# Moving the per-tile copies of the aggregated sums and counts from VectorE to ScalarE, and reading the one-hot comparison window from PSUM

A Trainium2 kernel in raw Bass, reviewed for correctness before it was run.

## The reference

~~~python
import numpy as np
import jax
import jax.numpy as jnp
def _softmax(x, axis=-1):
    return jax.nn.softmax(x, axis=axis)
def _gelu(x):
    return jax.nn.gelu(x, approximate=True)
def _silu(x):
    return jax.nn.silu(x)
def _sigmoid(x):
    return jax.nn.sigmoid(x)
def _layernorm(x, axis=-1, eps=1e-05):
    m = jnp.mean(x, axis=axis, keepdims=True)
    v = jnp.var(x, axis=axis, keepdims=True)
    return (x - m) / jnp.sqrt(v + eps)
def _scatter_add(tgt, idx, src, axis=0):
    return tgt.at[idx].add(src)
def _segment_sum(src, seg, n):
    return jax.ops.segment_sum(src, seg, n)
kernel_name = 'mk_gnn_preln_d1_gnn_r8_69c336'
def setup_inputs(seed: int=0):
    np.random.seed(seed)
    _w = jnp.asarray
    def _rec_inputs():
        import jax
        import jax.numpy as jnp
        _gk = jax.random.key(seed)
        x = -0.0003713 + 1 * jax.random.normal(jax.random.fold_in(_gk, 1), (12500, 128), jnp.float32)
        _s = jax.random.randint(jax.random.fold_in(_gk, 2), (100000,), 0, 12500, jnp.int32)
        _d = jax.random.randint(jax.random.fold_in(_gk, 3), (100000,), 0, 12500, jnp.int32)
        _loop = jnp.arange(12500, dtype=jnp.int32)
        src = jnp.concatenate([_s, _d, _loop])
        dst = jnp.concatenate([_d, _s, _loop])
        _o = jnp.argsort(dst, stable=True)
        src = src[_o]
        dst = dst[_o]
        return (x, src, dst)
    x, src, dst = _rec_inputs()
    def _L0_gnn_setup():
        import jax, jax.numpy as jnp
        import numpy as np
        N = 12500
        E = 100000
        IN = 128
        OUT = 128
        def layer_norm(x, g, b, eps=1e-05):
            m = x.mean(-1, keepdims=True)
            v = jnp.mean((x - m) ** 2, axis=-1, keepdims=True)
            return (x - m) * jax.lax.rsqrt(v + eps) * g + b
        key = jax.random.key(seed)
        ks = jax.random.split(key, 8)
        s = 1.0 / np.sqrt(IN)
        x = jax.random.normal(ks[0], (N, IN), jnp.float32)
        edge_index = jax.random.randint(ks[1], (2, E), 0, N)
        batch = jnp.zeros((N,), jnp.int32)
        W1a = jax.random.normal(ks[2], (IN, IN), jnp.float32) * s
        W1b = jax.random.normal(ks[3], (IN, IN), jnp.float32) * s
        ln1_g = jnp.ones((IN,), jnp.float32)
        ln1_b = jnp.zeros((IN,), jnp.float32)
        ln2_g = jnp.ones((IN,), jnp.float32)
        ln2_b = jnp.zeros((IN,), jnp.float32)
        w = jnp.ones((IN,), jnp.float32)
        W2a = jax.random.normal(ks[4], (IN, 2 * IN), jnp.float32) * (1.0 / np.sqrt(2 * IN))
        W2b = jax.random.normal(ks[5], (OUT, IN), jnp.float32) * s
        return {'x': x, 'edge_index': edge_index, 'batch': batch, 'W1a': W1a, 'W1b': W1b, 'ln1_g': ln1_g, 'ln1_b': ln1_b, 'w': w, 'ln2_g': ln2_g, 'ln2_b': ln2_b, 'W2a': W2a, 'W2b': W2b}
    _L0_gnn_all = _L0_gnn_setup()
    _L0_gnn_in = {k: v for k, v in _L0_gnn_all.items() if k in ('W1a', 'W1b', 'ln1_g', 'ln1_b', 'w', 'ln2_g', 'ln2_b', 'W2a', 'W2b')}
    del _L0_gnn_all
    return {'x': x, 'src': src, 'dst': dst, 'L0_gnn_W1a': _L0_gnn_in['W1a'], 'L0_gnn_W1b': _L0_gnn_in['W1b'], 'L0_gnn_ln1_g': _L0_gnn_in['ln1_g'], 'L0_gnn_ln1_b': _L0_gnn_in['ln1_b'], 'L0_gnn_w': _L0_gnn_in['w'], 'L0_gnn_ln2_g': _L0_gnn_in['ln2_g'], 'L0_gnn_ln2_b': _L0_gnn_in['ln2_b'], 'L0_gnn_W2a': _L0_gnn_in['W2a'], 'L0_gnn_W2b': _L0_gnn_in['W2b']}
def reference(x, src, dst, L0_gnn_W1a, L0_gnn_W1b, L0_gnn_ln1_g, L0_gnn_ln1_b, L0_gnn_w, L0_gnn_ln2_g, L0_gnn_ln2_b, L0_gnn_W2a, L0_gnn_W2b):
    import jax
    import jax.numpy as jnp
    def _L0_gnn_ref(x, edge_index, batch, W1a, W1b, ln1_g, ln1_b, w, ln2_g, ln2_b, W2a, W2b):
        import jax, jax.numpy as jnp
        import numpy as np
        N = 12500
        E = 100000
        IN = 128
        OUT = 128
        def layer_norm(x, g, b, eps=1e-05):
            m = x.mean(-1, keepdims=True)
            v = jnp.mean((x - m) ** 2, axis=-1, keepdims=True)
            return (x - m) * jax.lax.rsqrt(v + eps) * g + b
        n = x.shape[0]
        row, col = (edge_index[0], edge_index[1])
        msg = x[row]
        msg = jax.nn.relu(msg @ W1a.T) @ W1b.T
        sums = jax.ops.segment_sum(msg, col, num_segments=n)
        cnt = jax.ops.segment_sum(jnp.ones((msg.shape[0], 1), msg.dtype), col, num_segments=n)
        agg = sums / jnp.maximum(cnt, 1.0)
        agg = layer_norm(agg, ln1_g, ln1_b)
        fx = layer_norm(x + (x - agg) * w, ln2_g, ln2_b)
        out = jnp.concatenate([fx, agg], axis=1)
        return jax.nn.relu(out @ W2a.T) @ W2b.T
    edge_index = jnp.stack([src, dst])
    batch0 = jnp.zeros((12500,), jnp.int32)
    h = jnp.maximum(_layernorm(x, axis=-1), 0.0)
    x = x + _L0_gnn_ref(h, edge_index, batch0, L0_gnn_W1a, L0_gnn_W1b, L0_gnn_ln1_g, L0_gnn_ln1_b, L0_gnn_w, L0_gnn_ln2_g, L0_gnn_ln2_b, L0_gnn_W2a, L0_gnn_W2b)
    return x
_drawn_inputs = setup_inputs
def setup_inputs(seed=0):
    import zlib
    import numpy as np
    out = dict(_drawn_inputs(seed))
    spreads = {'L0_gnn_ln1_g': (1.0, 0.2),
     'L0_gnn_ln1_b': (0.0, 0.1),
     'L0_gnn_w': (1.0, 0.2),
     'L0_gnn_ln2_g': (1.0, 0.2),
     'L0_gnn_ln2_b': (0.0, 0.1)}
    factors = {}
    for name, (base, spread) in spreads.items():
        noise = np.random.default_rng([zlib.crc32(name.encode()), seed]).standard_normal(out[name].shape)
        drawn = base * np.exp(spread * noise) if base else spread * noise
        out[name] = jnp.asarray(drawn.astype(out[name].dtype))
    for name, factor in factors.items():
        out[name] = (out[name] * factor).astype(out[name].dtype)
    return out
~~~

## The kernel before

This version passed the check below.

Parts that the change does not touch are left out, as marked.

~~~python
from contextlib import ExitStack
import concourse.bass as bass
from concourse import mybir
F32 = mybir.dt.float32
I32 = mybir.dt.int32
ALU = mybir.AluOpType
ACT = mybir.ActivationFunctionType
AX = mybir.AxisListType
ds = bass.ds
P = 128
EPS = 1e-5
WIN = 64
BATCH = 7
CHUNKS = ((0, 6), (6, 6), (12, 5))
def gnn_kernel(nc, x, src, dst, W1a, W1b, ln1_g, ln1_b, w, ln2_g, ln2_b, W2a, W2b, out):
    N, D = x.shape
    E, = src.shape
    NT = -(-N // P)
    NPAD = NT * P
    LAST = N - (NT - 1) * P
    ET = -(-E // P)
    TPG = sum(n for _, n in CHUNKS)
    NG = -(-ET // TPG)
    NC = len(CHUNKS)
    EB = -(-ET // P)
    NB = NT // BATCH
    FULL = E // P
    TAIL = E - FULL * P
    LASTK = ET - (NG - 1) * TPG
    RAW = TPG - 1
    NR = NG - 1
    NR0 = 9
    ACC = max(NPAD, N + WIN)
# ... lines 34 to 37 left out
    table = nc.dram_tensor("messages", [NPAD, D], F32, kind="Internal").ap()
    with ExitStack() as ctx:
        def sb(name, shape, dt=F32):
            return ctx.enter_context(nc.sbuf_tensor(name, shape, dt))
        def sem(name):
            return ctx.enter_context(nc.semaphore(name))
# ... lines 44 to 77 left out
        ones = sb("ones", [P, P])
        win = sb("win", [P, WIN])
        eps = sb("eps", [P, 1])
        w_nat = early(acc, 5 * EB * P, 5, P)
        w_T = sb("w_T", [P, 5, P])
        vec = sb("vec", [P, 5])
# ... lines 84 to 99 left out
        hT = sb("hT", [P, 2, P])
        sum_now = sb("sum_now", [P, 2, P])
        cnt_now = sb("cnt_now", [1, 2, P])
        st2 = sb("st2", [P, 2, 6])
        mv2 = sb("mv2", [P, 2, 2])
# ... lines 105 to 117 left out
        drow = e_h[0:1, :].bitcast(I32)
        gT = e_hT
        ps = ctx.enter_context(nc.psum_tensor("ps", [P, 8, 512], F32))
        flat = ps[:, :, :].rearrange("p b c -> p (b c)")
        psT = [flat[:, 0:BATCH * P], flat[:, 1024:1024 + BATCH * P]]
        psR = [flat[:, 2048:2048 + BATCH * P], flat[:, 3072:3072 + BATCH * P]]
        psS = [ps[:, q, 0:NC * WIN] for q in range(2)]
        psC = [ps[0:1, q, 256:256 + NC * WIN] for q in range(2)]
        pEh, pEr = ps[:, 2, 0:P], ps[:, 2, 128:256]
        pSum, pY, pOut = ([ps[:, bank, a:a + P] for bank in (3, 4, 0, 2)] for a in (0, 128, 256))
        pCnt = [ps[:, bank, 384:385] for bank in (3, 4, 0, 2)]
        pH, pZ1, pZ2, pHid = ([ps[:, bank, a:a + P] for bank in (5, 6, 5, 7)] for a in (0, 128, 256, 384))
        def bank(t, q):
            return q + 2 if late(t) else q
        src_pad, dst_pad, x_pad = sem("src_pad"), sem("dst_pad"), sem("x_pad")
        src_in, dst_in = sem("src_in"), sem("dst_in")
        w_in, vec_in = sem("w_in"), sem("vec_in")
        ident_zero, consts = sem("ident_zero"), sem("consts")
        src_cast, dst_cast = sem("src_cast"), sem("dst_cast")
        src_turned, dst_turned = sem("src_turned"), sem("dst_turned")
        idx_set, dst_set = sem("idx_set"), sem("dst_set")
        base_sent = sem("base_sent")
        prep = sem("prep")
        bad_set, bad_summed, flag_set = sem("bad_set"), sem("bad_summed"), sem("flag_set")
        w_turned, w_set = sem("w_turned"), sem("w_set")
        vec_set, diag_set = sem("vec_set"), sem("diag_set")
        acc_zero = sem("acc_zero")
        x_in = [sem("x_in0"), sem("x_in1")]
        m_stats, m_joined, m_var, m_std, m_rstd, m_norm = (sem(n) for n in ("m_stats", "m_joined", "m_var", "m_std", "m_rstd", "m_norm"))
        m_h, m_hT, m_hTs, m_r, m_relu = (sem(n) for n in ("m_h", "m_hT", "m_hTs", "m_r", "m_relu"))
        r_out = [sem("r_out0"), sem("r_out1")]
        idx_ready = sem("idx_ready")
        got = [[sem(f"got{q}_{k}") for k in range(TPG)] for q in range(2)]
        gathers_begun = sem("gathers_begun")
        hot_made = sem("hot_made")
        hot_ready = sem("hot_ready")
        group_used = sem("group_used")
        sums_done, cnts_done = sem("sums_done"), sem("cnts_done")
        xn_in = [sem("xn_in0"), sem("xn_in1")]
        first_in, x_src_in, x_last_in = sem("first_in"), sem("x_src_in"), sem("x_last_in")
        e_var, e_std, e_rstd, e_norm, e_hs, e_turned, e_copied, e_made, e_msg = (
            sem(n) for n in ("e_var", "e_std", "e_rstd", "e_norm", "e_hs", "e_turned", "e_copied", "e_made", "e_msg"))
        u_h, u_hT, u_hTs = sem("u_h"), sem("u_hT"), sem("u_hTs")
        u_sums = sem("u_sums")
        u_raw, u_small, u_var, u_std, u_scale, u_z1, u_z1T, u_aT, u_y = (
            sem(n) for n in ("u_raw", "u_small", "u_var", "u_std", "u_scale", "u_z1", "u_z1T", "u_aT", "u_y"))
        u_var2, u_std2, u_scale2, u_z2, u_z2T, u_fT, u_hid, u_hids, u_o, u_res = (
            sem(n) for n in ("u_var2", "u_std2", "u_scale2", "u_z2", "u_z2T", "u_fT", "u_hid", "u_hids", "u_o", "u_res"))
        res_out = [sem("res_out0"), sem("res_out1")]
        g_idx, g_row, g_got, g_turned, g_copied, g_sum, g_cnt = (
            sem(n) for n in ("g_idx", "g_row", "g_got", "g_turned", "g_copied", "g_sum", "g_cnt"))
        vectors = (ln1_g, ln1_b, w, ln2_g, ln2_b)
        weights = (W1a, W1b, W2b, W2a[:, 0:D], W2a[:, D:2 * D])
# ... lines 171 to 173 left out
        def _(sp):
            sp.dma_start(idx_first[:, :], src[0:NR0 * TPG * P].rearrange("(g k p) -> p g k", k=TPG, p=P)[:, :, RAW],
                         allow_slow_non_contiguous=True).then_inc(first_in, 16)
            def load_edges(a, raw, pad, came):
# ... lines 178 to 205 left out
            AHEAD = 4
# ... lines 207 to 225 left out
            def load_tile(t, q):
                sp.dma_start(xn[:, q, :], x[ds(t * P, P), :]).then_inc(xn_in[q], 16)
            def store_tile(t, q, last=False):
                rows = LAST if last else P
                sp.wait_ge(u_res, t + 1)
                sp.dma_start(out[ds(t * P, rows), :], res[0:rows, q, :]).then_inc(res_out[q], 16)
            sp.wait_ge(flag_set, 1)
            flag = sp.value_load(flag_i[0:1, 0:1], min_val=0, max_val=1)
            with sp.If(flag != 0):
                sp.dma_start(drow[:, :], dst[0:P].rearrange("(o e) -> o e", o=1)).then_inc(g_row, 16)
                with sp.Fori(1, FULL) as j:
                    sp.wait_ge(g_sum, j)
                    sp.dma_start(drow[:, :], dst[ds(j * P, P)].rearrange("(o e) -> o e", o=1)).then_inc(g_row, 16)
                sp.wait_ge(g_sum, FULL)
                sp.dma_start(drow[:, 0:TAIL], dst[FULL * P:E].rearrange("(o e) -> o e", o=1)).then_inc(g_row, 16)
            load_tile(0, 0)
# ... lines 242 to 308 left out
        def _(pe):
            pe.wait_ge(consts, 5)
            pe.wait_ge(src_cast, 1)
            def turn_edges(f, turned):
                for b in range(EB):
                    last = nc.tensor.transpose(flat[:, b * P:(b + 1) * P], f[:, b, :], ident[:, :])
                last.then_inc(turned, 1)
            turn_edges(src_f, src_turned)
            pe.wait_ge(w_in, 16 * len(weights))
            for k in range(len(weights)):
                last = nc.tensor.transpose(flat[:, 2048 + k * P:2048 + (k + 1) * P], w_nat[:, k, :], ident[:, :])
            last.then_inc(w_turned, 1)
            pe.wait_ge(idx_set, 1)
            pe.wait_ge(w_set, 1)
            def turn_h(i, q):
# ... lines 324 to 327 left out
                for k in range(BATCH):
                    last = nc.tensor.transpose(psT[q][:, k * P:(k + 1) * P], hb[:, q, k, :], ident[:, :])
                last.then_inc(m_hT, 1)
            def multiply_h(i, q):
                b = 2 * i + q
# ... lines 333 to 335 left out
                for k in range(BATCH):
                    last = nc.tensor.matmul(psR[q][:, k * P:(k + 1) * P], hTb[:, q, k * P:(k + 1) * P], W1aT,
                                            start=True, stop=True)
                last.then_inc(m_r, 1)
            for q in range(2):
                turn_h(0, q)
# ... lines 342 to 350 left out
            for c, (first, _) in enumerate(CHUNKS):
                last = nc.tensor.matmul(ps[:, 6, c * NG:(c + 1) * NG], ones[0:1, :],
                                        key[0:1, first:NG * TPG:TPG], start=True, stop=True)
            last.then_inc(base_sent, 1)
            pe.wait_ge(bad_set, 1)
            nc.tensor.matmul(ps[0:1, 7, 0:1], ones[:, 0:1], bad[:, 3:4], start=True, stop=True).then_inc(bad_summed, 1)
            pe.wait_ge(diag_set, 2)
            pe.wait_ge(flag_set, 1)
            def sums(t, q):
                pe.wait_ge(u_sums, 2 * t + 2)
                nc.tensor.matmul(pSum[bank(t, q)], sum_now[:, q, :], W1bT, start=True, stop=True)
                nc.tensor.matmul(pCnt[bank(t, q)], cnt_now[:, q, :], ones[0:1, 0:1], start=True, stop=True).then_inc(u_raw, 1)
            def turn_node_h(t, q):
                pe.wait_ge(u_h, t + 1)
# ... lines 365 to 391 left out
            raw_steps = {12: turn_raw, 15: multiply_raw}
            def group(i, q, first=False, nodes=1, tiles=TPG, plan=None):
                g = 2 * i + q
                pe.wait_ge(hot_ready, g + 1)
                if not first:
                    pe.wait_ge(sums_done, NC * (g - 1))
                    pe.wait_ge(cnts_done, NC * (g - 1))
                for c, (k0, n) in enumerate(CHUNKS):
                    for k in range(k0, min(k0 + n, tiles)):
# ... lines 401 to 434 left out
            with pe.Else():
                def turn_tile(j, first):
                    pe.wait_ge(g_got, 16 * (j + 1))
                    if not first:
                        pe.wait_ge(g_copied, j)
                    nc.tensor.transpose(ps[:, 0, 0:P], gat[:, 0, 0, :], ident[:, :]).then_inc(g_turned, 1)
                turn_tile(0, True)
                with pe.Fori(1, ET) as j:
# ... lines 443 to 451 left out
        def _(act):
            act.wait_ge(consts, 5)
            def std(i, q):
                b = 2 * i + q
                act.wait_ge(m_var, b + 1)
                nc.scalar.activation(sd1[:, q, :], var1[:, q, :], ACT.Sqrt, bias=eps[:, 0:1]).then_inc(m_std, 1)
            def normalise(i, q):
                b = 2 * i + q
                act.wait_ge(m_norm, b + 1)
                if not (isinstance(i, int) and b < 2):
                    act.wait_ge(m_hT, b - 1)
                for k in range(BATCH):
                    t = b * BATCH + k
                    last = nc.scalar.activation(hb[:, q, k, :], cnt_rows[:, ds(t * D, D)], ACT.Relu,
                                                scale=rs_all[:, ds(t, 1)], bias=nm_all[:, ds(t, 1)])
                last.then_inc(m_h, 1)
            def relu(i, q):
                b = 2 * i + q
                act.wait_ge(m_r, b + 1)
                if not (isinstance(i, int) and b < 2):
                    act.wait_ge(r_out[q], 16 * i)
                nc.scalar.activation(rb[:, q, :, :].rearrange("p t d -> p (t d)"), psR[q], ACT.Relu).then_inc(m_relu, 1)
            std(0, 0)
# ... lines 475 to 478 left out
            for q in range(2):
                normalise(1, q)
                std(1 + q, 1 - q)
                relu(0, q)
            with act.Fori(2, NB // 2 - 1) as i:
                for q in range(2):
                    normalise(i, q)
                    std(i + q, 1 - q)
                    relu(i - 1, q)
            i = NB // 2 - 1
            normalise(i, 0)
            std(i, 1)
            relu(i - 1, 0)
            normalise(i, 1)
            relu(i - 1, 1)
            relu(i, 0)
            relu(i, 1)
            def node_h(t, q, i):
                if late(t):
                    act.wait_ge(x_last_in, 32)
                else:
                    act.wait_ge(xn_in[q], 16 * (i + 1))
                nc.scalar.activation(hn[:, q, :], x_of(t, q), ACT.Relu, scale=rs_all[:, ds(t, 1)],
                                     bias=nm_all[:, ds(t, 1)]).then_inc(u_h, 1)
            def keep_node_h(t, q, i):
                act.wait_ge(u_hT, t + 1)
                nc.scalar.copy(hT[:, q, :], pH[bank(t, q)]).then_inc(u_hTs, 1)
            def std_sum(t, q, i):
                act.wait_ge(u_small, 3 * t + 3)
                nc.scalar.activation(small[:, q, 3:4], small[:, q, 2:3], ACT.Sqrt).then_inc(u_std, 1)
            def scale_agg(t, q, i):
                act.wait_ge(u_z1T, t + 1)
                nc.scalar.activation(aT[:, q, :], pZ1[bank(t, q)], ACT.Identity, scale=vec[:, 0:1],
                                     bias=vec[:, 1:2]).then_inc(u_aT, 1)
            def std_mix(t, q, i):
                act.wait_ge(u_var2, t + 1)
                nc.scalar.activation(small[:, q, 5:6], mv3[:, q, 1:2], ACT.Sqrt, bias=eps[:, 0:1]).then_inc(u_std2, 1)
            def scale_fx(t, q, i):
                act.wait_ge(u_z2T, t + 1)
                nc.scalar.activation(fT[:, q, :], pZ2[bank(t, q)], ACT.Identity, scale=vec[:, 3:4],
                                     bias=vec[:, 4:5]).then_inc(u_fT, 1)
            def relu_hidden(t, q, i):
                act.wait_ge(u_hid, t + 1)
                nc.scalar.activation(hid[:, q, :], pHid[bank(t, q)], ACT.Relu).then_inc(u_hids, 1)
            def raw_std(g):
                act.wait_ge(e_var, g + 1)
                nc.scalar.activation(e_sc[:, 0:1], e_mv[:, 1:2], ACT.Sqrt, bias=eps[:, 0:1]).then_inc(e_std, 1)
            def raw_h(g):
                act.wait_ge(e_norm, g + 1)
                nc.scalar.activation(e_h[:, :], x_src[:, ds(g, 1), :].rearrange("p o d -> p (o d)"), ACT.Relu,
                                     scale=e_sc[:, 1:2], bias=e_sc[:, 2:3]).then_inc(e_hs, 1)
            def raw_keep(g):
                act.wait_ge(e_turned, g + 1)
                nc.scalar.copy(e_hT[:, :], pEh).then_inc(e_copied, 1)
            def raw_relu(g, q, first):
                act.wait_ge(e_made, g + 1)
                if not first:
                    act.wait_ge(group_used, g - 1)
                nc.scalar.activation(gat[:, q, RAW, :], pEr, ACT.Relu).then_inc(e_msg, 1)
            update = (node_h, std_sum, keep_node_h, scale_agg, std_mix, scale_fx, relu_hidden)
            def group(i, q, nodes=1, raws=1):
                g = 2 * i + q
                node = (g - 3, 1 - q, i - 2 + q)
                if nodes:
                    for f in update:
                        f(*node)
                if raws:
                    raw_std(g + 1)
                    raw_h(g + 1)
                    raw_keep(g + 1)
                    raw_relu(g + 1, 1 - q, False)
            act.wait_ge(vec_in, 16 * len(vectors))
            act.wait_ge(flag_set, 1)
            flag = act.value_load(flag_i[0:1, 0:1], min_val=0, max_val=1)
            with act.If(flag == 0):
                raw_std(0)
                raw_h(0)
                raw_keep(0)
                raw_relu(0, 0, True)
                raw_std(1)
                raw_h(1)
                raw_keep(1)
                raw_relu(1, 1, True)
                group(0, 1, nodes=0)
                group(1, 0, nodes=0)
                group(1, 1)
                with act.Fori(2, NG // 2 - 1) as i:
                    for q in range(2):
                        group(i, q)
                group(NG // 2 - 1, 0, raws=0)
                n4, n3, n2, n1 = ((NT - n, n % 2, (NT - n) // 2) for n in (4, 3, 2, 1))
                for f, n in ((node_h, n4), (std_sum, n4), (keep_node_h, n4), (scale_agg, n4),
                             (node_h, n3), (std_mix, n4), (keep_node_h, n3), (scale_fx, n4), (std_sum, n3),
                             (scale_agg, n3), (relu_hidden, n4), (node_h, n2), (node_h, n1), (keep_node_h, n2),
                             (std_mix, n3), (std_sum, n2), (keep_node_h, n1), (std_sum, n1), (scale_fx, n3),
                             (scale_agg, n2), (relu_hidden, n3), (scale_agg, n1), (std_mix, n2), (std_mix, n1),
                             (scale_fx, n2), (scale_fx, n1), (relu_hidden, n2), (relu_hidden, n1)):
                    f(*n)
            with act.Else():
                with act.Fori(0, NT // 2 - 1) as i:
                    for q in range(2):
                        for f in update:
                            f(2 * i + q, q, i)
                for q in range(2):
                    for f in update:
                        f(NT - 2 + q, q, NT // 2 - 1)
        @block.vector
        def _(dve):
            nc.vector.memset(ones[:, :], 1.0).then_inc(consts, 1)
            nc.vector.memset(eps[:, :], EPS).then_inc(consts, 1)
            nc.vector.memset(dst_raw[:, EB - 1, :], N).then_inc(dst_pad, 1)
            nc.vector.memset(idx[:, EB * P:], 0)
            nc.vector.memset(key[:, EB * P:NG * TPG], float(N))
            nc.vector.memset(key[:, NG * TPG:], 0.0)
            dve.wait_ge(src_in, 48)
            nc.vector.tensor_copy(src_f[:, :, :], src_raw[:, :, :]).then_inc(src_cast, 1)
# ... lines 595 to 599 left out
            def find_keys():
# ... lines 601 to 603 left out
                nc.vector.tensor_copy(base_b[:, :, :].rearrange("p g c -> p c g"),
                                      ps[:, 6, 0:NC * NG].rearrange("p (c g) -> p c g", c=NC)).then_inc(prep, 1)
                dve.wait_ge(prep, 1)
                dve.wait_ge(dst_set, 1)
                nc.vector.tensor_copy(base_i[:, :], base_b[0:1, :, :].rearrange("p g c -> p (g c)")).then_inc(prep, 1)
                by_group = key[:, 0:NG * TPG].rearrange("p (g k) -> p g k", k=TPG)
                for c, (k0, n) in enumerate(CHUNKS):
                    nc.vector.tensor_tensor(by_group[:, :, k0:k0 + n], by_group[:, :, k0:k0 + n],
                                            base_b[:, :, c:c + 1].broadcast_to([P, NG, n]), ALU.subtract).then_inc(prep, 1)
                nc.vector.tensor_tensor(slack[:, :, :], base_b[:, :, :],
                                        least[:, :].unsqueeze(2).broadcast_to([P, NG, NC]), ALU.subtract).then_inc(prep, 1)
                dve.wait_ge(prep, 6)
                nc.vector.tensor_reduce(bad[:, 0:1], key[:, 0:NG * TPG], AX.X, ALU.max).then_inc(prep, 1)
                nc.vector.tensor_reduce(bad[:, 1:2], key[:, 0:NG * TPG], AX.X, ALU.min).then_inc(prep, 1)
                nc.vector.tensor_reduce(bad[:, 2:3], slack[:, :, :], AX.XY, ALU.min).then_inc(prep, 1)
                dve.wait_ge(prep, 9)
                nc.vector.tensor_scalar(bad[:, 3:4], bad[:, 0:1], float(WIN), None, ALU.is_ge).then_inc(prep, 1)
                for m in (1, 2):
                    dve.wait_ge(prep, 9 + m)
                    last = nc.vector.scalar_tensor_tensor(out=bad[:, 3:4], in0=bad[:, m:m + 1], scalar=0.0,
                                                          in1=bad[:, 3:4], op0=ALU.is_lt, op1=ALU.add)
                    last.then_inc(prep if m == 1 else bad_set, 1)
                dve.wait_ge(bad_summed, 1)
                nc.vector.tensor_scalar(flag_i[:, :], ps[0:1, 7, 0:1], 1.0, None, ALU.min).then_inc(flag_set, 1)
            def set_diagonals():
                dve.wait_ge(vec_in, 16 * len(vectors))
                dve.wait_ge(consts, 5)
                nc.vector.tensor_scalar(vec2[:, 0:1], vec[:, 2:3], 1.0, None, ALU.add).then_inc(vec_set, 1)
                nc.vector.tensor_scalar(vec2[:, 1:2], vec[:, 2:3], -1.0, None, ALU.mult).then_inc(vec_set, 1)
                dve.wait_ge(vec_set, 2)
                nc.vector.tensor_scalar(diag_h[:, :], ident[:, :], vec2[:, 0:1], None, ALU.mult).then_inc(diag_set, 1)
                nc.vector.tensor_scalar(diag_a[:, :], ident[:, :], vec2[:, 1:2], None, ALU.mult).then_inc(diag_set, 1)
            def spreads(i, q, extra=0):
                b = 2 * i + q
                dve.wait_ge(x_in[q], 16 * (i + 1) + extra)
                for k in range(BATCH):
                    last = nc.vector.bn_stats(st1[:, q, k, :], cnt_rows[:, ds((b * BATCH + k) * D, D)])
                last.then_inc(m_stats, 1)
                dve.wait_ge(m_stats, b + 1)
                ev, od = st1[:, q, :, 0:3], st1[:, q, :, 3:6]
# ... lines 644 to 652 left out
            def scales(i, q):
                b = 2 * i + q
                dve.wait_ge(m_std, b + 1)
                nc.vector.reciprocal(rs_all[:, ds(b * BATCH, BATCH)], sd1[:, q, :]).then_inc(m_rstd, 1)
                dve.wait_ge(m_rstd, b + 1)
                nc.vector.scalar_tensor_tensor(out=nm_all[:, ds(b * BATCH, BATCH)], in0=mean2[:, q, :], scalar=-0.5,
                                               in1=rs_all[:, ds(b * BATCH, BATCH)],
                                               op0=ALU.mult, op1=ALU.mult).then_inc(m_norm, 1)
            def keep_h(i, q):
# ... lines 662 to 687 left out
            set_diagonals()
            find_keys()
            def ready_indices(i, q, first=False):
                g = 2 * i + q
                if not first:
                    dve.wait_ge(group_used, g - 1)
                nc.vector.tensor_copy(idx_now[:, q, :], idx[:, ds(g * TPG, TPG)]).then_inc(idx_ready, 1)
            def ready_hot(i, q):
                g = 2 * i + q
                nc.vector.tensor_tensor(hot[:, q, :, :], win[:, :].unsqueeze(1).broadcast_to([P, TPG, WIN]),
                                        key[:, ds(g * TPG, TPG)].unsqueeze(2).broadcast_to([P, TPG, WIN]),
                                        ALU.is_equal).then_inc(hot_made, 1)
            def ready_counts(i, q):
                dve.wait_ge(hot_made, 2 * i + q + 1)
                for c, (k0, n) in enumerate(CHUNKS):
                    last = nc.vector.tensor_reduce(hot_sum[:, q, c, :], hot[:, q, k0:k0 + n, :].rearrange("p k w -> p w k"),
                                                   AX.X, ALU.add)
                last.then_inc(hot_ready, 1)
            def ready_group(i, q, first):
                ready_indices(i, q, first)
                ready_hot(i, q)
                ready_counts(i, q)
            def load_bases(i, q, chunks=NC):
                return [dve.value_load(base_i[0:1, ds((2 * i + q) * NC + c, 1)], min_val=0, max_val=N)
                        for c in range(chunks)]
            def add_group(i, q, bases):
                g = 2 * i + q
                dve.wait_ge(group_used, g + 1)
                for c, at in enumerate(bases):
                    dve.wait_ge(sums_done, g * NC + c)
                    nc.vector.tensor_tensor(acc[:, ds(at, WIN)], acc[:, ds(at, WIN)],
                                            psS[q][:, c * WIN:(c + 1) * WIN], ALU.add).then_inc(sums_done, 1)
                    dve.wait_ge(cnts_done, g * NC + c)
                    nc.vector.tensor_tensor(cnt[:, ds(at, WIN)], cnt[:, ds(at, WIN)],
                                            psC[q][:, c * WIN:(c + 1) * WIN], ALU.add).then_inc(cnts_done, 1)
            def raw_stats(g):
                nc.vector.bn_stats(e_st[:, :], x_src[:, ds(g, 1), :].rearrange("p o d -> p (o d)"))
                dve.drain()
                nc.vector.bn_aggr(e_mv[:, :], e_st[:, :]).then_inc(e_var, 1)
                dve.wait_ge(e_std, g + 1)
                nc.vector.reciprocal(e_sc[:, 1:2], e_sc[:, 0:1]).then_inc(e_rstd, 1)
                dve.wait_ge(e_var, g + 1)
                dve.wait_ge(e_rstd, g + 1)
                nc.vector.scalar_tensor_tensor(out=e_sc[:, 2:3], in0=e_mv[:, 0:1], scalar=-1.0, in1=e_sc[:, 1:2],
                                               op0=ALU.mult, op1=ALU.mult).then_inc(e_norm, 1)
            def take_sums(t, q, i):
                nc.vector.tensor_copy(sum_now[:, q, :], acc[:, ds(t * P, P)]).then_inc(u_sums, 1)
                nc.vector.tensor_copy(cnt_now[:, q, :], cnt[:, ds(t * P, P)]).then_inc(u_sums, 1)
            def agg_stats(t, q, i):
                dve.wait_ge(u_raw, t + 1)
                nc.vector.bn_stats(st2[:, q, :], pSum[bank(t, q)])
                nc.vector.tensor_scalar(small[:, q, 0:1], pCnt[bank(t, q)], 1.0, None, ALU.max).then_inc(u_small, 1)
                dve.wait_ge(u_small, 3 * t + 1)
                nc.vector.scalar_tensor_tensor(out=small[:, q, 1:2], in0=small[:, q, 0:1], scalar=EPS,
                                               in1=small[:, q, 0:1], op0=ALU.mult, op1=ALU.mult).then_inc(u_small, 1)
                dve.drain()
                nc.vector.bn_aggr(mv2[:, q, :], st2[:, q, :]).then_inc(u_var, 1)
                dve.wait_ge(u_small, 3 * t + 2)
                dve.wait_ge(u_var, t + 1)
                nc.vector.tensor_tensor(small[:, q, 2:3], small[:, q, 1:2], mv2[:, q, 1:2], ALU.add).then_inc(u_small, 1)
            def agg_norm(t, q, i):
                dve.wait_ge(u_std, t + 1)
                nc.vector.reciprocal(small[:, q, 4:5], small[:, q, 3:4]).then_inc(u_scale, 1)
                dve.wait_ge(u_scale, t + 1)
                nc.vector.tensor_scalar(z1[:, q, :], pSum[bank(t, q)], mv2[:, q, 0:1], small[:, q, 4:5],
                                        ALU.subtract, ALU.mult).then_inc(u_z1, 1)
            def mix_stats(t, q, i):
                dve.wait_ge(u_y, t + 1)
                nc.vector.bn_stats(st3[:, q, :], pY[bank(t, q)])
                dve.drain()
                nc.vector.bn_aggr(mv3[:, q, :], st3[:, q, :]).then_inc(u_var2, 1)
            def mix_norm(t, q, i):
                dve.wait_ge(u_std2, t + 1)
                nc.vector.reciprocal(small[:, q, 6:7], small[:, q, 5:6]).then_inc(u_scale2, 1)
                dve.wait_ge(u_scale2, t + 1)
                dve.wait_ge(u_var2, t + 1)
                nc.vector.tensor_scalar(z2[:, q, :], pY[bank(t, q)], mv3[:, q, 0:1], small[:, q, 6:7],
                                        ALU.subtract, ALU.mult).then_inc(u_z2, 1)
            def residual(t, q, i):
                dve.wait_ge(u_o, t + 1)
                if late(t):
                    dve.wait_ge(x_last_in, 32)
                    dve.wait_ge(res_out[q], 16 * i)
                else:
                    dve.wait_ge(xn_in[q], 16 * (i + 1))
                nc.vector.tensor_tensor(res[:, q, :], pOut[bank(t, q)], x_of(t, q), ALU.add).then_inc(u_res, 1)
            update = (take_sums, agg_stats, agg_norm, mix_stats, mix_norm, residual)
            dve.wait_ge(flag_set, 1)
            flag = dve.value_load(flag_i[0:1, 0:1], min_val=0, max_val=1)
            for q in range(2):
                dve.wait_ge(r_out[q], 16 * (NB // 2))
            with dve.If(flag == 0):
                ready_group(0, 0, True)
                ready_group(0, 1, True)
                nc.vector.memset(acc[:, :], 0.0).then_inc(acc_zero, 1)
                dve.wait_ge(x_src_in, 16 * NR)
                raw_stats(0)
                raw_stats(1)
                nc.vector.memset(cnt[:, :], 0.0).then_inc(acc_zero, 1)
                dve.wait_ge(acc_zero, 2)
                add_group(0, 0, load_bases(0, 0))
                ready_group(1, 0, False)
                raw_stats(2)
                add_group(0, 1, load_bases(0, 1))
                ready_group(1, 1, False)
                raw_stats(3)
                dve.wait_ge(sums_done, NC * 2)
                dve.wait_ge(cnts_done, NC * 2)
                take_sums(0, 0, 0)
                def body(i, q):
                    g = 2 * i + q
                    node = (g - 3, 1 - q, i - 2 + q)
                    bases = load_bases(i - 1 + q, 1 - q)
                    ready_indices(i + q, 1 - q)
                    agg_stats(*node)
                    agg_norm(*node)
                    ready_hot(i + q, 1 - q)
                    mix_stats(*node)
                    mix_norm(*node)
                    if not (isinstance(g, int) and g + 1 >= NR):
                        raw_stats(g + 1)
                    add_group(i - 1 + q, 1 - q, bases)
                    ready_counts(i + q, 1 - q)
                    residual(*node)
                    dve.wait_ge(sums_done, NC * g)
                    dve.wait_ge(cnts_done, NC * g)
                    take_sums(g - 2, q, i - 1)
                body(1, 1)
                with dve.Fori(2, NG // 2 - 1) as i:
                    for q in range(2):
                        body(i, q)
                body(NG // 2 - 1, 0)
                n4, n3, n2, n1 = ((NT - n, n % 2, (NT - n) // 2) for n in (4, 3, 2, 1))
                chunks = sum(k0 < LASTK for k0, _ in CHUNKS)
                agg_stats(*n4)
                bases = load_bases(NG // 2 - 1, 0)
                agg_norm(*n4)
                add_group(NG // 2 - 1, 0, bases)
                dve.wait_ge(sums_done, NC * (NG - 1))
                dve.wait_ge(cnts_done, NC * (NG - 1))
                take_sums(*n3)
                mix_stats(*n4)
                bases = load_bases(NG // 2 - 1, 1, chunks)
                mix_norm(*n4)
                agg_stats(*n3)
                agg_norm(*n3)
                add_group(NG // 2 - 1, 1, bases)
                last = NC * (NG - 1) + chunks
                dve.wait_ge(sums_done, last)
                dve.wait_ge(cnts_done, last)
                take_sums(*n2)
                take_sums(*n1)
                residual(*n4)
                mix_stats(*n3)
                agg_stats(*n2)
                mix_norm(*n3)
                agg_stats(*n1)
                agg_norm(*n2)
                agg_norm(*n1)
                mix_stats(*n2)
                residual(*n3)
                mix_norm(*n2)
                mix_stats(*n1)
                mix_norm(*n1)
                residual(*n2)
                residual(*n1)
            with dve.Else():
                nc.vector.memset(acc[:, :], 0.0).then_inc(acc_zero, 1)
                nc.vector.memset(cnt[:, :], 0.0).then_inc(acc_zero, 1)
                dve.wait_ge(acc_zero, 2)
                def add_edges(j, n):
                    dve.wait_ge(g_row, 16 * (j + 1))
                    dve.wait_ge(g_turned, j + 1)
                    nc.vector.tensor_copy(gT[:, :], ps[:, 0, 0:P]).then_inc(g_copied, 1)
                    dve.drain()
                    with dve.Fori(0, n) as e:
                        at = dve.value_load(drow[0:1, ds(e, 1)], min_val=0, max_val=N - 1)
                        nc.vector.tensor_tensor(acc[:, ds(at, 1)], acc[:, ds(at, 1)], gT[:, ds(e, 1)], ALU.add)
                        nc.vector.tensor_tensor(cnt[:, ds(at, 1)], cnt[:, ds(at, 1)], ones[0:1, 0:1], ALU.add)
                        dve.drain()
                    dve.drain().then_inc(g_sum, 1)
                with dve.Fori(0, FULL) as j:
                    nc.vector.tensor_copy(idx_now[:, 0, 0:1], idx[:, ds(j, 1)]).then_inc(g_idx, 1)
                    add_edges(j, P)
                nc.vector.tensor_copy(idx_now[:, 0, 0:1], idx[:, FULL:FULL + 1]).then_inc(g_idx, 1)
                add_edges(FULL, TAIL)
                dve.wait_ge(g_sum, ET)
                with dve.Fori(0, NT // 2 - 1) as i:
                    for q in range(2):
                        for f in update:
                            f(2 * i + q, q, i)
                for q in range(2):
                    for f in update:
                        f(NT - 2 + q, q, NT // 2 - 1)
_INS = ['x', 'src', 'dst', 'L0_gnn_W1a', 'L0_gnn_W1b', 'L0_gnn_ln1_g', 'L0_gnn_ln1_b', 'L0_gnn_w', 'L0_gnn_ln2_g',
        'L0_gnn_ln2_b', 'L0_gnn_W2a', 'L0_gnn_W2b']
def kernel(**inputs):
# ... lines 885 to 890 left out
    for name in _INS:
        a = _np.ascontiguousarray(inputs[name])
        arrays[f"in_{name}_dram"] = a
        args.append(nc.dram_tensor(f"in_{name}_dram", a.shape, _mybir.dt.from_np(a.dtype), kind="ExternalInput").ap())
    out = nc.dram_tensor("out_0_dram", inputs['x'].shape, _mybir.dt.float32, kind="ExternalOutput").ap()
# ... lines 896 to 899 left out
~~~

## The change

The change takes work off VectorE in the pipelined edge-and-node loop. The copies of a node tile's sums and counts into `sum_now` and `cnt_now` move to ScalarE, which waits on `sums_done` and `cnts_done` between two of its raw-message steps. The constant window that the one-hot compare reads is copied once into a spare corner of PSUM bank 7, so that `ready_hot` has only one SBUF input and no longer contends with GpSimd's SBUF reads. Arithmetic, tile order and semaphore totals are meant to stay the same.

~~~diff
--- before.py
+++ after.py
@@ -123,8 +123,9 @@
         psR = [flat[:, 2048:2048 + BATCH * P], flat[:, 3072:3072 + BATCH * P]]
         psS = [ps[:, q, 0:NC * WIN] for q in range(2)]
         psC = [ps[0:1, q, 256:256 + NC * WIN] for q in range(2)]
         pEh, pEr = ps[:, 2, 0:P], ps[:, 2, 128:256]
+        pWin = ps[:, 7, 512 - WIN:512]
         pSum, pY, pOut = ([ps[:, bank, a:a + P] for bank in (3, 4, 0, 2)] for a in (0, 128, 256))
         pCnt = [ps[:, bank, 384:385] for bank in (3, 4, 0, 2)]
         pH, pZ1, pZ2, pHid = ([ps[:, bank, a:a + P] for bank in (5, 6, 5, 7)] for a in (0, 128, 256, 384))
         def bank(t, q):
@@ -137,8 +138,9 @@
         src_turned, dst_turned = sem("src_turned"), sem("dst_turned")
         idx_set, dst_set = sem("idx_set"), sem("dst_set")
         base_sent = sem("base_sent")
         prep = sem("prep")
+        win_set = sem("win_set")
         bad_set, bad_summed, flag_set = sem("bad_set"), sem("bad_summed"), sem("flag_set")
         w_turned, w_set = sem("w_turned"), sem("w_set")
         vec_set, diag_set = sem("vec_set"), sem("diag_set")
         acc_zero = sem("acc_zero")
@@ -492,8 +494,16 @@
             normalise(i, 1)
             relu(i - 1, 1)
             relu(i, 0)
             relu(i, 1)
+            def take_sums(t, q, i):
+                nc.scalar.copy(sum_now[:, q, :], acc[:, ds(t * P, P)]).then_inc(u_sums, 1)
+                nc.scalar.copy(cnt_now[:, q, :], cnt[:, ds(t * P, P)]).then_inc(u_sums, 1)
+            def take_after(added, *nodes):
+                act.wait_ge(sums_done, added)
+                act.wait_ge(cnts_done, added)
+                for node in nodes:
+                    take_sums(*node)
             def node_h(t, q, i):
                 if late(t):
                     act.wait_ge(x_last_in, 32)
                 else:
@@ -535,17 +545,20 @@
                 if not first:
                     act.wait_ge(group_used, g - 1)
                 nc.scalar.activation(gat[:, q, RAW, :], pEr, ACT.Relu).then_inc(e_msg, 1)
             update = (node_h, std_sum, keep_node_h, scale_agg, std_mix, scale_fx, relu_hidden)
-            def group(i, q, nodes=1, raws=1):
+            def group(i, q, nodes=1, raws=1, take=1):
                 g = 2 * i + q
                 node = (g - 3, 1 - q, i - 2 + q)
                 if nodes:
                     for f in update:
                         f(*node)
                 if raws:
                     raw_std(g + 1)
                     raw_h(g + 1)
+                if take:
+                    take_after(NC * g, (g - 2, q, i - 1))
+                if raws:
                     raw_keep(g + 1)
                     raw_relu(g + 1, 1 - q, False)
             act.wait_ge(vec_in, 16 * len(vectors))
             act.wait_ge(flag_set, 1)
@@ -558,30 +571,36 @@
                 raw_std(1)
                 raw_h(1)
                 raw_keep(1)
                 raw_relu(1, 1, True)
-                group(0, 1, nodes=0)
+                group(0, 1, nodes=0, take=0)
                 group(1, 0, nodes=0)
                 group(1, 1)
                 with act.Fori(2, NG // 2 - 1) as i:
                     for q in range(2):
                         group(i, q)
                 group(NG // 2 - 1, 0, raws=0)
                 n4, n3, n2, n1 = ((NT - n, n % 2, (NT - n) // 2) for n in (4, 3, 2, 1))
-                for f, n in ((node_h, n4), (std_sum, n4), (keep_node_h, n4), (scale_agg, n4),
-                             (node_h, n3), (std_mix, n4), (keep_node_h, n3), (scale_fx, n4), (std_sum, n3),
-                             (scale_agg, n3), (relu_hidden, n4), (node_h, n2), (node_h, n1), (keep_node_h, n2),
-                             (std_mix, n3), (std_sum, n2), (keep_node_h, n1), (std_sum, n1), (scale_fx, n3),
+                for f in (node_h, std_sum, keep_node_h, scale_agg):
+                    f(*n4)
+                node_h(*n3)
+                take_after(NC * (NG - 1), n3)
+                for f, n in ((std_mix, n4), (keep_node_h, n3), (scale_fx, n4), (std_sum, n3), (scale_agg, n3),
+                             (relu_hidden, n4), (node_h, n2), (node_h, n1), (keep_node_h, n2)):
+                    f(*n)
+                take_after(NC * (NG - 1) + sum(k0 < LASTK for k0, _ in CHUNKS), n2, n1)
+                for f, n in ((std_mix, n3), (std_sum, n2), (keep_node_h, n1), (std_sum, n1), (scale_fx, n3),
                              (scale_agg, n2), (relu_hidden, n3), (scale_agg, n1), (std_mix, n2), (std_mix, n1),
                              (scale_fx, n2), (scale_fx, n1), (relu_hidden, n2), (relu_hidden, n1)):
                     f(*n)
             with act.Else():
+                act.wait_ge(g_sum, ET)
                 with act.Fori(0, NT // 2 - 1) as i:
                     for q in range(2):
-                        for f in update:
+                        for f in (take_sums,) + update:
                             f(2 * i + q, q, i)
                 for q in range(2):
-                    for f in update:
+                    for f in (take_sums,) + update:
                         f(NT - 2 + q, q, NT // 2 - 1)
         @block.vector
         def _(dve):
             nc.vector.memset(ones[:, :], 1.0).then_inc(consts, 1)
@@ -623,8 +642,9 @@
                     last = nc.vector.scalar_tensor_tensor(out=bad[:, 3:4], in0=bad[:, m:m + 1], scalar=0.0,
                                                           in1=bad[:, 3:4], op0=ALU.is_lt, op1=ALU.add)
                     last.then_inc(prep if m == 1 else bad_set, 1)
                 dve.wait_ge(bad_summed, 1)
+                nc.vector.tensor_copy(pWin, win[:, :]).then_inc(win_set, 1)
                 nc.vector.tensor_scalar(flag_i[:, :], ps[0:1, 7, 0:1], 1.0, None, ALU.min).then_inc(flag_set, 1)
             def set_diagonals():
                 dve.wait_ge(vec_in, 16 * len(vectors))
                 dve.wait_ge(consts, 5)
@@ -693,9 +713,9 @@
                     dve.wait_ge(group_used, g - 1)
                 nc.vector.tensor_copy(idx_now[:, q, :], idx[:, ds(g * TPG, TPG)]).then_inc(idx_ready, 1)
             def ready_hot(i, q):
                 g = 2 * i + q
-                nc.vector.tensor_tensor(hot[:, q, :, :], win[:, :].unsqueeze(1).broadcast_to([P, TPG, WIN]),
+                nc.vector.tensor_tensor(hot[:, q, :, :], pWin.unsqueeze(1).broadcast_to([P, TPG, WIN]),
                                         key[:, ds(g * TPG, TPG)].unsqueeze(2).broadcast_to([P, TPG, WIN]),
                                         ALU.is_equal).then_inc(hot_made, 1)
             def ready_counts(i, q):
                 dve.wait_ge(hot_made, 2 * i + q + 1)
@@ -729,11 +749,8 @@
                 dve.wait_ge(e_var, g + 1)
                 dve.wait_ge(e_rstd, g + 1)
                 nc.vector.scalar_tensor_tensor(out=e_sc[:, 2:3], in0=e_mv[:, 0:1], scalar=-1.0, in1=e_sc[:, 1:2],
                                                op0=ALU.mult, op1=ALU.mult).then_inc(e_norm, 1)
-            def take_sums(t, q, i):
-                nc.vector.tensor_copy(sum_now[:, q, :], acc[:, ds(t * P, P)]).then_inc(u_sums, 1)
-                nc.vector.tensor_copy(cnt_now[:, q, :], cnt[:, ds(t * P, P)]).then_inc(u_sums, 1)
             def agg_stats(t, q, i):
                 dve.wait_ge(u_raw, t + 1)
                 nc.vector.bn_stats(st2[:, q, :], pSum[bank(t, q)])
                 nc.vector.tensor_scalar(small[:, q, 0:1], pCnt[bank(t, q)], 1.0, None, ALU.max).then_inc(u_small, 1)
@@ -770,14 +787,15 @@
                     dve.wait_ge(res_out[q], 16 * i)
                 else:
                     dve.wait_ge(xn_in[q], 16 * (i + 1))
                 nc.vector.tensor_tensor(res[:, q, :], pOut[bank(t, q)], x_of(t, q), ALU.add).then_inc(u_res, 1)
-            update = (take_sums, agg_stats, agg_norm, mix_stats, mix_norm, residual)
+            update = (agg_stats, agg_norm, mix_stats, mix_norm, residual)
             dve.wait_ge(flag_set, 1)
             flag = dve.value_load(flag_i[0:1, 0:1], min_val=0, max_val=1)
             for q in range(2):
                 dve.wait_ge(r_out[q], 16 * (NB // 2))
             with dve.If(flag == 0):
+                dve.wait_ge(win_set, 1)
                 ready_group(0, 0, True)
                 ready_group(0, 1, True)
                 nc.vector.memset(acc[:, :], 0.0).then_inc(acc_zero, 1)
                 dve.wait_ge(x_src_in, 16 * NR)
@@ -790,11 +808,8 @@
                 raw_stats(2)
                 add_group(0, 1, load_bases(0, 1))
                 ready_group(1, 1, False)
                 raw_stats(3)
-                dve.wait_ge(sums_done, NC * 2)
-                dve.wait_ge(cnts_done, NC * 2)
-                take_sums(0, 0, 0)
                 def body(i, q):
                     g = 2 * i + q
                     node = (g - 3, 1 - q, i - 2 + q)
                     bases = load_bases(i - 1 + q, 1 - q)
@@ -808,11 +823,8 @@
                         raw_stats(g + 1)
                     add_group(i - 1 + q, 1 - q, bases)
                     ready_counts(i + q, 1 - q)
                     residual(*node)
-                    dve.wait_ge(sums_done, NC * g)
-                    dve.wait_ge(cnts_done, NC * g)
-                    take_sums(g - 2, q, i - 1)
                 body(1, 1)
                 with dve.Fori(2, NG // 2 - 1) as i:
                     for q in range(2):
                         body(i, q)
@@ -822,22 +834,14 @@
                 agg_stats(*n4)
                 bases = load_bases(NG // 2 - 1, 0)
                 agg_norm(*n4)
                 add_group(NG // 2 - 1, 0, bases)
-                dve.wait_ge(sums_done, NC * (NG - 1))
-                dve.wait_ge(cnts_done, NC * (NG - 1))
-                take_sums(*n3)
                 mix_stats(*n4)
                 bases = load_bases(NG // 2 - 1, 1, chunks)
                 mix_norm(*n4)
                 agg_stats(*n3)
                 agg_norm(*n3)
                 add_group(NG // 2 - 1, 1, bases)
-                last = NC * (NG - 1) + chunks
-                dve.wait_ge(sums_done, last)
-                dve.wait_ge(cnts_done, last)
-                take_sums(*n2)
-                take_sums(*n1)
                 residual(*n4)
                 mix_stats(*n3)
                 agg_stats(*n2)
                 mix_norm(*n3)
@@ -870,9 +874,8 @@
                     nc.vector.tensor_copy(idx_now[:, 0, 0:1], idx[:, ds(j, 1)]).then_inc(g_idx, 1)
                     add_edges(j, P)
                 nc.vector.tensor_copy(idx_now[:, 0, 0:1], idx[:, FULL:FULL + 1]).then_inc(g_idx, 1)
                 add_edges(FULL, TAIL)
-                dve.wait_ge(g_sum, ET)
                 with dve.Fori(0, NT // 2 - 1) as i:
                     for q in range(2):
                         for f in update:
                             f(2 * i + q, q, i)
~~~

## The check

The check is the build for the chip, then a run in the instruction-level simulator with its race detector on. The run must end, and the outputs must be finite and agree with the reference within bounds. The ways it can end:

A. it passes
B. a data race: two accesses to the same memory (SBUF, PSUM or DRAM) that nothing orders, a PSUM bank conflict among them
C. a semaphore race: a wait that different increments can meet, or an increment or clear that is not ordered with a wait and can change what the wait sees
D. deadlock or hang: instructions wait on each other for ever, whether the build finds the cycle, the simulator stops, or the run times out
E. NaN or inf turns up in an output or on the way
F. wrong values: finite, but they differ from the reference by more than the check allows
G. a read of memory that was never written or still holds another tile's data, or an access out of bounds
H. the build refuses the kernel: no space, an operand or instruction that the hardware rules do not allow, or a check of the builder such as low-precision accumulation
I. the chip stops the program with an error

## The review, before the run

The shapes give NT=98, ET=1661, NG=98, NC=3, LASTK=12, so the last group has 2 chunks.

**`acc`/`cnt`: written by VectorE, now read by ScalarE.**
- RAW: `take_after(NC * g, (g - 2, q, i - 1))` waits for both semaphores, so groups 0..g-1 are in. The memsets precede those adds.
- WAR: the next write is `add_group(g)` in VectorE body g+1. It follows `agg_stats(g-2)`, which waits `u_raw >= g-1`. That needs PE `sums(g-2)`, which needs `u_sums` from this very copy. The write is ordered whatever the bases are.
- Tail: `add_group(97)` follows `agg_stats(*n3)`, so the same chain holds. Nothing is added after the copies of n2 and n1.
- The removed VectorE waits are not needed between adds. `add_group` still waits `g * NC + c` itself.

**Counts.**
- ScalarE copies tile 0 at g=2 (wait 6), tile 1 at g=3 (wait 9), tiles 2..93 in the loop g=4..95, and tile 94 at g=96 (wait 288).
- It then copies n3=95 at 291, and n2, n1 at 293. VectorE reaches exactly 291+2=293.
- `u_sums` is raised by one engine in tile order, so PE's `2 * t + 2` keeps its meaning.
- `take=0` at g=1 avoids tile -1.

**`sum_now`/`cnt_now` slots.** The copy of g-2 overwrites slot g-4. ScalarE has already run `std_sum(g-3)`, which waits `u_small`. VectorE raises that after `u_raw >= g-2`, so PE has read both slots. In the tail, `std_sum` of n4 and n3 precedes the copies of n2 and n1.

**`pSum` banks 3/4.** PE `sums(t)` waits only on `u_sums`, which used to imply VectorE progress. It still does: the copy of t waits for `add_group(t+1)` in body t+2, after `residual(t-2)` in body t+1. `residual(t-1)` is no longer ordered, but it reads the other bank. For n2 (bank 0) `sums_done` 293 covers the last read of `psS[0]`. For n1 (bank 2) ScalarE's own order covers `pEr`.

**`pWin`, bank 7 columns 448:512.**
- It overlaps `pHid[3]` (columns 384:512) and shares a bank with `pH[3]`, both used for a late odd tile.
- In the steady loop banks 0-6 carry everything visible, so VectorE's reads meet no other engine in bank 7.
- The last `ready_hot` is group 97, in body g=96. PE's first write for n1 waits `u_h` 98, which ScalarE gives after `scale_agg(n3)`, hence after `agg_norm(n3)` on VectorE. That is ordered.
- The write follows `dve.wait_ge(bad_summed, 1)`, with PE past the `psR[1]` phase. The read follows `win_set`.
- `psR[1]` reaches only column 383 of bank 7.
- `win` should be covered by `consts >= 5`, waited on in `set_diagonals()` just before.
- The compare has one PSUM input and one SBUF input, and the PSUM write is fp32. The Trainium skill's PSUM page allows both.

**Deadlock, steady state.** ScalarE holds `raw_keep(g+1)` until `add_group(g-1)`. That needs `raw_std(g+1)`, which is earlier on ScalarE. It also needs PE group g-1, and node g-3 steps that must precede `turn_raw` at step 12, since `raw_h` already depended on them. PE waits for `raw_keep` only at step 15 of group g. There is no cycle. In the prologue, `add_group(1)` precedes `raw_stats(3)`, so the wait for 6 is free.

**Deadlock, tail: the place that deserves the least trust.**
- The copy of n3 now follows `scale_agg(n4)`. The copies of n2 and n1 follow `relu_hidden(n4)` and `keep_node_h(n2)`.
- If PE's omitted plan ran `sums(n2)` before `turn_node_h(n2)`, or `sums(n3)` before n4's z1 transpose, this would lock.
- The old orders argue against it. VectorE finishes `agg_norm(n4)` before n3's copy and takes `mix_stats(n3)` before `agg_stats(n2)`. ScalarE kept n2's h before `std_mix(n3)` and `std_sum(n2)`.
- The list is split exactly at those points, which fits a PE order of h(n2) first.

**Fallback branch.** ScalarE waits `g_sum >= ET`. Slot reuse is covered by `std_sum`.

**Numerics.** These are fp32 copies, with no value changed.

Chances: A 77%, B 6%, C 2%, D 10%, E 0.5%, F 1.5%, G 1%, H 1.5%, I 0.5%.

Forecast: A.

## The result

The version passed the check.

## An earlier try

An earlier version of this change failed with a data race:

~~~text
PsumBankConflict: PSUM bank conflict (core 0): PE WRITE(ps) and the earlier DVE WRITE(ps) both use PSUM bank 7, partitions 0-31, and nothing orders them: the earlier instruction is DVE instruction #238 and engine PE is only synchronized with DVE instructions through #237. Two engines may not access one 2048-byte PSUM bank within the same 32-partition quadrant at the same time, reads included and whether or not their bytes overlap (here partitions 0-127 on DVE and 0-0 on PE): the bank is one single-ported RAM per partition and the hardware does not arbitrate. On trn2 the NEFF runs to completion and NRT reports TRAINIUM_NC_ERROR_TYPE_PSUM_COLLISION (NRT_EXEC_COMPLETED_WITH_ERR, code 1004), a colliding read can return corrupted data and a colliding Activation or DVE write is mostly dropped; measured for every pairing of a PE write, an Activation read or write and a DVE read or write in one block, clean across quadrants and across banks. Order the two with a semaphore wait, or put them on different banks. (neuron-cc's scheduler fences such pairs, in a pass concourse does not run; Tile serializes the accesses to each PSUM bank.)
[cut]
~~~

From that version to this one:

~~~diff
--- before.py
+++ after.py
@@ -636,20 +636,20 @@
                 nc.vector.tensor_reduce(bad[:, 1:2], key[:, 0:NG * TPG], AX.X, ALU.min).then_inc(prep, 1)
                 nc.vector.tensor_reduce(bad[:, 2:3], slack[:, :, :], AX.XY, ALU.min).then_inc(prep, 1)
                 dve.wait_ge(prep, 9)
                 nc.vector.tensor_scalar(bad[:, 3:4], bad[:, 0:1], float(WIN), None, ALU.is_ge).then_inc(prep, 1)
                 for m in (1, 2):
                     dve.wait_ge(prep, 9 + m)
                     last = nc.vector.scalar_tensor_tensor(out=bad[:, 3:4], in0=bad[:, m:m + 1], scalar=0.0,
                                                           in1=bad[:, 3:4], op0=ALU.is_lt, op1=ALU.add)
                     last.then_inc(prep if m == 1 else bad_set, 1)
+                dve.wait_ge(bad_summed, 1)
                 nc.vector.tensor_copy(pWin, win[:, :]).then_inc(win_set, 1)
-                dve.wait_ge(bad_summed, 1)
                 nc.vector.tensor_scalar(flag_i[:, :], ps[0:1, 7, 0:1], 1.0, None, ALU.min).then_inc(flag_set, 1)
             def set_diagonals():
                 dve.wait_ge(vec_in, 16 * len(vectors))
                 dve.wait_ge(consts, 5)
                 nc.vector.tensor_scalar(vec2[:, 0:1], vec[:, 2:3], 1.0, None, ALU.add).then_inc(vec_set, 1)
                 nc.vector.tensor_scalar(vec2[:, 1:2], vec[:, 2:3], -1.0, None, ALU.mult).then_inc(vec_set, 1)
                 dve.wait_ge(vec_set, 2)
                 nc.vector.tensor_scalar(diag_h[:, :], ident[:, :], vec2[:, 0:1], None, ALU.mult).then_inc(diag_set, 1)
                 nc.vector.tensor_scalar(diag_a[:, :], ident[:, :], vec2[:, 1:2], None, ALU.mult).then_inc(diag_set, 1)
~~~

## Why

**The write of `pWin` into bank 7.** This place is settled by runs. `find_keys` now reads `dve.wait_ge(bad_summed, 1)`, then `nc.vector.tensor_copy(pWin, win[:, :]).then_inc(win_set, 1)`. PE's one-element matmul into `ps[0:1, 7, 0:1]` raises `bad_summed`, so that write is over before VectorE touches the bank.

The earlier try had the two lines the other way round. The wait just before PE's matmul is on `bad_set`, which the VectorE instruction just before the copy raises. The tool said "engine PE is only synchronized with DVE instructions through #237", and the copy was #238. The columns, 0 and 448:512, do not overlap, but the bank is what counts. The swap is the whole printed difference from that try, and this version passes.

**Later use of bank 7.** In `ready_hot`, `pWin` is read by VectorE alone, after `dve.wait_ge(win_set, 1)`. `body(NG // 2 - 1, 0)` has g=96 and makes the last compare, for group 97. Bank 7 next serves as `pH[3]` for a late odd tile. On ScalarE, `node_h` of n3 follows `scale_agg` of n4, and `node_h` of n1 follows `scale_agg` of n3. Those wait on results of VectorE's `agg_norm(*n4)` and `agg_norm(*n3)`, both placed after that body. The order holds for either odd tile, although the body of `late` is left out.

**`acc` and `cnt` across engines.** Body g on VectorE (the prologue for g=2) adds group g-1, so `sums_done` and `cnts_done` stand at 3g after it. ScalarE's `take_after(NC * g, (g - 2, q, i - 1))` waits for exactly that: 6 for tile 0, 9 for tile 1, 288 for tile 94. The tail waits are 291 for tile 95, and 293 for tiles 96 and 97, because the last group has 12 edge tiles and so two chunks.

The next add is `add_group(g)`, in body g+1 or, for g=96, in the tail. It follows `agg_stats` of tile g-2, which waits `u_raw`. PE raises `u_raw` only after `pe.wait_ge(u_sums, 2 * t + 2)`, and the second of those increments is ScalarE's copy of `cnt`. A wait of `NC * (g - 1)` would let the copy run beside the adds of group g-1 (not run).

**`sum_now` and `cnt_now`.** The copy of tile t reuses the slot of t-2. In the loop ScalarE has already passed `std_sum` of t-1, whose `u_small` count follows `u_raw` at t, so PE has read the old slot. In the tail, `std_sum` of n4 and of n3 both precede `take_after(..., n2, n1)`.

**The first groups.** `group(0, 1, nodes=0, take=0)` skips a copy of tile -1. `group(1, 0, nodes=0)` takes tile 0. Dropping `take=0` would ask for tile -1 (not run).

**Deadlock.** In `group`, `raw_std` and `raw_h` come before the new wait, so VectorE's `raw_stats(g+1)`, which precedes its `add_group`, gets `e_std`. The tail depends on PE lines left out. On the path the run took, the pass shows no cycle.

**Not settled.** Nothing shows which side of `flag` the check took. By reading, the other branch orders its copies after its adds through `act.wait_ge(g_sum, ET)` on ScalarE. The hoped-for speed gain is not shown by any run.

## On a chip

The simulator pass gives no timing. The Trainium skill's pages on SBUF and VectorE support that two SBUF inputs contend with GpSimd's reads, but also list a larger fixed cycle count for VectorE's PSUM sources than for SBUF sources, so whether `pWin` pays on a chip is open. By the tool message shown, a chip too needs PE's matmul and the `pWin` copy ordered, as the `bad_summed` wait does, or put in different banks; no chip run is shown.

## The review in hindsight

The forecast was right. The deciding step for the moved copies was the chain from `add_group(g)` back through `agg_stats`, `u_raw` and `u_sums` to ScalarE's copy, together with the counts 6, 9, 288, 291 and 293.

For bank 7 the review quoted the right line, `dve.wait_ge(bad_summed, 1)`, but gave a thin reason: "with PE past the `psR[1]` phase". The access that made this line necessary is the matmul into `ps[0:1, 7, 0:1]`, which the review never named. It also noted that "`psR[1]` reaches only column 383 of bank 7", which rules out overlapping bytes but not a conflict, since a bank conflict does not need overlapping bytes. ScalarE's own read of `psR[1]` in `relu` was not traced either.

It placed the least trust in the tail's PE order. That was fair given the omitted lines, but the earlier try shows that the start-up write into bank 7 was a spot one line away from failing.

## What to carry to other kernels

When spare columns of a PSUM bank are given a new use, list every access by any other engine to that bank and quadrant, one-element matmuls included, and find the wait that orders each against the new one; disjoint columns do not help there. A semaphore raised just before an instruction does not cover that instruction, so place the new access after the wait for the other engine's completion. When a copy moves to another engine, recheck at least the count that shows its source is complete, the chain that holds back the next write to that source, the readers of the slot it overwrites, and any order that other engines drew from the copy's old place.
